# A change to a kernel

A Trainium2 kernel in raw Bass. Each change is traced through the code before it is run; then its result is given, and at the end why.

## The inputs

The reference program's inputs, by name, type and shape:

~~~text
x: float32 [6250, 128]
src: int32 [106250]
dst: int32 [106250]
edge_weight: float32 [106250]
L0_gnn_W1l: float32 [128, 128]
L0_gnn_b1l: float32 [128]
L0_gnn_W1r: float32 [128, 128]
L0_gnn_W2l: float32 [128, 128]
L0_gnn_b2l: float32 [128]
L0_gnn_W2r: float32 [128, 128]
L1_gnn_W_conv: float32 [128, 64]
L1_gnn_b_conv: float32 [64]
L1_gnn_W_lin: float32 [64, 128]
L1_gnn_b_lin: float32 [128]
L2_gnn_W1: float32 [128, 128]
L2_gnn_b1: float32 [128]
L2_gnn_W2: float32 [128, 128]
L2_gnn_b2: float32 [128]
L3_gnn_batch_ptr: int32 [11]
L3_gnn_W: float32 [3, 4, 128, 128]
L3_gnn_bias: float32 [3, 128]
L3_gnn_gamma: float32 [3, 128]
L3_gnn_beta: float32 [3, 128]
~~~

## The kernel

This version passes the check below. Parts that the changes do not touch are left out, as marked.

~~~python
import concourse.bass as bass
from concourse import mybir
from contextlib import ExitStack
F32 = mybir.dt.float32
I32 = mybir.dt.int32
ALU = mybir.AluOpType
ACT = mybir.ActivationFunctionType
P = 128
N, D, E = 6250, 128, 106250
D1 = 64
TILES = -(-N // P)
LAST = N - (TILES - 1) * P
CHUNKS = 832
STEPS = CHUNKS + TILES - 1
# ... lines 15 to 17 left out
NQ = 16
RING = 64
SUB = 8
BATCH = 4
BODY = 16
GT = 7
GROUPS = TILES // GT
PAD_DST = 1 << 20
EPS = 1e-5
HOPS = 3
LAYERS = 3
LINKS = 24
STAGES = 5
assert RING >= NQ + TILES - 1 and STEPS % (BODY) == 0 and CHUNKS % RING == 0 and TILES % GT == 0
C0 = 432
T0 = 25
TEND = 31
WALK = C0 + TEND + 1
WIDE = (TILES - T0) * P
EDGE0 = C0 * P
LANE = (CHUNKS - C0) * P // P
QS = 8
# ... lines 40 to 48 stand in the diff
    ctx = ExitStack()
    with ctx:
        def sb(name, shape, dt=F32):
            return ctx.enter_context(nc.sbuf_tensor(name, shape, dt))
        def pb(name, shape):
# ... lines 54 to 60 stand in the diff
        counts = nc.dram_tensor("counts", (TILES * P, WIDE), F32, kind="Internal").ap()
        weights = nc.dram_tensor("weights", (TILES * P, WIDE), F32, kind="Internal").ap()
        x_kept = nc.dram_tensor("x_kept", (TILES, P, D), F32, kind="Internal").ap().rearrange("t p d -> p t d")
        xres = sb("xres", [P, TILES, D])
        hcur = sb("hcur", [P, TILES, D])
        outacc = xres
        acc = sb("acc", [P, TILES, D])
        degs = sb("degs", [P, TILES, 2])
        rcnt = sb("rcnt", [P, TILES])
        dinv = sb("dinv", [P, 2, TILES])
# ... lines 71 to 76 left out
        flag = sb("flag", [1, 4])
# ... lines 78 to 80 left out
        matrix = sb("matrix", [P, 2, WIDE])
        hrow = sb("hrow", [P, 2, D])
# ... lines 83 to 86 left out
        ring = sb("ring", [P, RING, D])
# ... lines 88 to 90 left out
        zin = zz[:, 0:2 * GT, :]
        zT = zz[:, 2 * GT:4 * GT, :]
        zflat = zz[:, :, :].rearrange("p t d -> p (t d)")[:, 0:WIDE]
        tb = sb("tb", [P, GT, D])
# ... lines 95 to 99 left out
        w0 = sb("w0", [P, 4, D])
        wc = sb("wc", [P, D1])
        wlin = sb("wlin", [D1, D])
        bc = sb("bc", [D1, 1])
        w2 = sb("w2", [P, 2, D])
        w3 = sb("w3", [P, LAYERS * (HOPS + 1), D])
        rows = sb("rows", [P, len(ROWS), D])
        rows3 = sb("rows3", [P, 3, LAYERS, D])
        ident = sb("ident", [P, P])
# ... lines 109 to 124 left out
        tile_f = oflat[0:1, 3584:3584 + STEPS]
# ... lines 126 to 139 left out
        pwide = pb("pwide", [P, WIDE])
        pT = pwide[:, 0:2048]
        pO = pwide[:, 2048:3072]
# ... lines 143 to 147 left out
        landed = [sem(f"landed{q}") for q in range(NQ)]
# ... lines 149 to 155 left out
        lanes_in, p_flag, v_flag, lanes_ready, lane_staged, swept, sweep_ready, merge_ps, x_copied, kept = names(
            "lanes_in p_flag v_flag lanes_ready lane_staged swept sweep_ready merge_ps x_copied kept")
        zeroed_counts, zeroed_weights = ([sem(f"zeroed_{m}{i}") for i in range(2)] for m in ("counts", "weights"))
        acc_final = sem("acc_final")
        v_same = sem("v_same")
        acc_merged = sem("acc_merged")
        scattered = [sem(f"scattered{q}") for q in range(QS)]
        arrived = [sem(f"arrived{q}") for q in range(2)]
        pool_go, pe_go, act_go, dve_go, sp_go = names("pool_go pe_go act_go dve_go sp_go")
# ... lines 165 to 171 stand in the diff
                self.hybrid = hybrid
                self.steps = WALK if hybrid else STEPS
                self.chunks = C0 if hybrid else CHUNKS
            def step(self, a):
                return a * self.steps + (STEP0 + DEG)
            def added(self, a):
                return a * (self.steps + 1) + (ACC0 + DEG + 1)
            def built(self, a):
# ... lines 180 to 189 left out
        def zero(eng, matrix_, zeroed, go):
            def one(s, par):
                eng.dma_start(matrix_[bass.ds(s * P, P), :], zflat).then_inc(zeroed[par], 16)
# ... lines 193 to 199 left out
            eng.wait_ge(zeroed[0], TILES // 2 * 16)
            one(TILES - 1, 0)
        def wait_zeroed(eng, zeroed):
            for par in range(2):
                eng.wait_ge(zeroed[par], (TILES + 1 - par) // 2 * 16)
        def stages(eng, way, stage_of):
            for a in range(STAGES):
                stage_of(way, a, a, None)
# ... lines 208 to 213 stand in the diff
            return kind in (0, 1, "hop1")
        block = ctx.enter_context(nc.Block())
        @block.sync
        def _(sp):
            d, s, w = A["dst"], A["src"], A["edge_weight"]
            sp.wait_ge(v_nat, 3)
            for nat, a in ((dnat_i, d), (snat_i, s), (wnat, w)):
                k6 = 6 * P
# ... lines 222 to 225 left out
            sp.dma_start(xres[:, 0:TILES - 1, :],
                         A["x"][0:(TILES - 1) * P, :].rearrange("(t p) d -> p t d", p=P)).then_inc(in_x, 16)
            sp.dma_start(xres[0:LAST, TILES - 1, :], A["x"][(TILES - 1) * P:N, :]).then_inc(in_x, 16)
            sp.wait_ge(v_nat, 6)
            sp.dma_start(dst_pad.rearrange("(k p) e -> p k e", p=P), dnat).then_inc(pad_out, 16)
            sp.dma_start(wgt_pad.rearrange("(k p) e -> p k e", p=P), wnat).then_inc(pad_out, 16)
            sp.dma_start(src_pad.rearrange("(k p) e -> p k e", p=P), snat).then_inc(pad_out, 16)
            sp.dma_start(first_dst[:, :], d[EDGE0:EDGE0 + 1].rearrange("(p e) -> p e", p=1)).then_inc(lanes_in, 16)
            sp.wait_ge(pad_out, 48)
            for to, pad, by in ((l_dst, dst_pad, 0), (l_dst2, dst_pad, LAP), (l_src, src_pad, 0), (l_wgt, wgt_pad, 0)):
# ... lines 236 to 242 stand in the diff
                def dense(way, a, kind, layer):
                    if way.hybrid:
                        m = weights if layer is not None else counts
                        mv_ = m.rearrange("(s p) n -> p s n", p=P)
                        if kind == 0:
                            for q in range(QS):
                                sp.wait_ge(scattered[q], LAP * 32)
                            sp.wait_ge(x_copied, 16)
                        else:
                            sp.wait_ge(table_done, a * (GROUPS * 16))
# ... lines 253 to 275 stand in the diff
                        sp.dma_start(x_kept, hcur[:, :, :]).then_inc(kept, 16)
                stages(sp, way, dense)
                total = STAGES + LAYERS * HOPS
                sp.wait_ge(tb_ready, total * GROUPS)
                sp.dma_start(xres[:, :, :], x_kept).then_inc(kept, 16)
                for g in range(GROUPS):
                    sp.wait_ge(tb_ready, total * GROUPS + g + 1)
                    lo, hi = g * GT, (g + 1) * GT
                    n = GT if hi < TILES else GT - 1
                    sp.dma_start(out_v[:, lo:lo + n, :], tb[:, 0:n, :]).then_inc(out_done, 16)
                    if n < GT:
                        sp.dma_start(out[(TILES - 1) * P:N, :], tb[0:LAST, GT - 1, :]).then_inc(out_done, 16)
# ... lines 288 to 291 left out
        def _(pool):
# ... lines 293 to 296 left out
            pool.memset(ident[:, :], 0.0).then_inc(g_const, 1)
# ... lines 298 to 307 left out
            def scatter(which, m, rounds, first):
                for par in range(2):
                    before = which * LAP + rounds * 2 + par
                    pool.wait_ge(lane_staged, before + 1)
                    for q in range(QS):
                        if not first or par:
                            pool.wait_ge(scattered[q], before * 16)
                            pool.wait_ge(scattered[(q + 1) % QS], before * 16)
                        pool.sem_inc(pool_go, 1)
                        pool.indirect_dma_start(
                            out=m.rearrange("s (n a) -> (s n) a", a=1),
                            out_offset=bass.IndirectOffsetOnAxis(ap=lane_i[:, par, q:q + 1], axis=0),
# ... lines 320 to 330 left out
            def gather(way, a, kind, layer):
                if kind == 0:
                    pool.wait_ge(v_tabs, 1)
                    pool.wait_ge(x_copied, 16)
                else:
                    pool.wait_ge(table_done, a * (GROUPS * 16))
                    pool.sem_inc(pool_go, 1)
                def lap(it, n, lag=False):
                    for s in range(0, n, SUB):
                        pool.wait_ge(pe_step, way.step(a) + it * RING + (s + SUB - NQ))
                        if s % NQ == 0:
                            pool.wait_ge(idx_staged, a * (way.chunks // NQ) + it * (RING // NQ) + (s // NQ + 1))
                        pool.sem_inc(pool_go, 1)
                        for c in range(s, s + SUB):
# ... lines 345 to 351 stand in the diff
                with pool.Fori(0, laps) as it:
                    lap(it, RING)
                if rest:
                    lap(laps, rest, way.hybrid)
            ways(pool, "pool", whole)
        @block.scalar
        def _(act):
            for i, n in enumerate(SQUARE):
                act.dma_start(wraw[:, i, :], A[n]).then_inc(in_w, 16)
            act.dma_start(wc[:, :], A["L1_gnn_W_conv"]).then_inc(in_w, 16)
            act.dma_start(wlin[:, :], A["L1_gnn_W_lin"]).then_inc(in_w, 16)
            act.dma_start(bc[:, :], A["L1_gnn_b_conv"].rearrange("(n a) -> n a", a=1)).then_inc(in_w, 16)
            act.dma_start(w2[:, 0, :], A["L2_gnn_W1"]).then_inc(in_w, 16)
            act.dma_start(w2[:, 1, :], A["L2_gnn_W2"]).then_inc(in_w, 16)
            act.dma_start(w3[:, :, :], A["L3_gnn_W"].rearrange("l k i o -> i (l k) o")).then_inc(in_w, 16)
# ... lines 367 to 372 left out
            def whole(way):
                if way.hybrid:
# ... lines 375 to 378 left out
                    def stage_round(which, r, par, first):
                        if not first:
                            for q in range(QS):
                                act.wait_ge(scattered[q], (which * LAP + par - 1) * 16 + r * 32)
                            act.sem_inc(act_go, 1)
# ... lines 384 to 386 left out
                        act.activation(lane_v[:, par:par + 1, :], (wgt_v if which else ones_v)[:, this, :],
                                       ACT.Copy).then_inc(lane_staged, 1)
# ... lines 389 to 397 left out
                with act.Fori(0, GROUPS) as g:
                    root(act, g + (3 + LAYERS) * GROUPS)
            def dense(way, a, kind, layer):
                if kind == 0:
                    act.wait_ge(v_tabs, 1)
                    wait_zeroed(act, zeroed_weights)
                def quarter(it, q):
                    act.wait_ge(pe_step, way.step(a) + it * RING + ((q + 1) * NQ - RING))
# ... lines 406 to 423 stand in the diff
                    for j in range(GT):
                        ins = act.activation(zin[:, j, :], acc[:, bass.ds(g * GT + j, 1), :], ACT.Copy,
                                             scale=scale[:, bass.ds(g * GT + j, 1)])
                    if uses_h(kind):
                        ins = act.activation(zin[:, GT:2 * GT, :], (xres if kind == 0 else hcur)[:, bass.ds(g * GT, GT), :],
                                             ACT.Copy)
                    ins.then_inc(z_ready, 1)
                def transposed(g):
                    act.wait_ge(zt_ps, a * GROUPS + g + 1)
                    act.sem_inc(act_go, 1)
                    for lo in range(0, n, 4):
                        hi = min(lo + 4, n)
                        last = act.activation(zT[:, lo:hi, :].rearrange("p t n -> p (t n)"),
                                              pT[:, lo * P:hi * P], ACT.Copy)
                    last.then_inc(zt_ready, 1)
                def hidden(g):
                    if kind == 2:
                        act.wait_ge(h64_ps, g + 1)
                        act.sem_inc(act_go, 1)
                        for lo, hi in ((0, 4), (4, 7)):
                            last = act.activation(zT[0:D1, GT + lo:GT + hi, :].rearrange("p t n -> p (t n)"),
                                                  pT[0:D1, lo * P:hi * P], ACT.Relu, bias=bc[:, :])
                        last.then_inc(h64_ready, 1)
                def norm(g):
                    first = {1: 0, 2: 1, 4: 2}.get(kind)
                    if first is not None:
# ... lines 450 to 462 stand in the diff
                    hidden(g + 1)
                transposed(GROUPS - 1)
                norm(GROUPS - 2)
                hidden(GROUPS - 1)
                norm(GROUPS - 1)
            def root(act, n):
                act.wait_ge(var_ready, n + 1)
                act.sem_inc(act_go, 1)
# ... lines 471 to 473 left out
        def _(pe):
# ... lines 475 to 480 left out
            for s in range(CG):
                n = min(P, STEPS - s * P)
                for k in range(CG):
                    last = pe.matmul(pT[0:n, 1024 + s:1025 + s], ge[:, k, s * P:s * P + n], ones[:, 0:1],
                                     start=(k == 0), stop=(k == CG - 1))
            last.then_inc(p_tabs, 1)
            pe.wait_ge(v_nat, 6)
            for k in range(CG):
                last = pe.transpose(pO[:, k * P:(k + 1) * P], snat[:, k, :], ident[:, :])
            last.then_inc(p_tabs, 1)
            pe.wait_ge(in_w, 16 * (10 + len(ROWS) + 3))
            for i in range(4):
                last = pe.transpose(pstep[0][:, i * P:(i + 1) * P], wraw[:, i, :], ident[:, :])
            last.then_inc(p_tabs, 1)
# ... lines 495 to 497 left out
            for k in range(CG):
                last = pe.transpose(pT[:, k * P:(k + 1) * P], dstep[:, k, :], ident[:, :])
            last.then_inc(p_tabs, 1)
            for k in range(CG):
                last = pe.transpose(pT[:, 1024 + k * P:1024 + (k + 1) * P], wstep[:, k, :], ident[:, :])
            last.then_inc(p_tabs, 1)
# ... lines 504 to 506 left out
            with pe.Fori(0, STEPS // BODY) as it:
                for j in range(BODY):
                    if j % BATCH == 0:
                        pe.wait_ge(hot_ready, it * (BODY // BATCH) + (j // BATCH + 1))
                        pe.sem_inc(pe_go, 1)
                        pe.wait_ge(acc_done, it * BODY + (ACC0 + j - (BATCH - 1)))
                        pe.sem_inc(pe_go, 1)
# ... lines 514 to 517 left out
            def step(way, a, it, j, gathers, lag):
                if j % BATCH == 0:
                    pe.wait_ge(hot_ready, way.built(a) + it * (BODY // BATCH) + (j // BATCH + 1))
                    pe.wait_ge(acc_done, way.added(a) + it * BODY + (j - (BATCH - 1)))
                if gathers:
                    pe.wait_ge(landed[j], (a * (way.chunks // NQ) + it + (0 if lag else 1)) * 16)
                pe.sem_inc(pe_go, 1)
                slot = pe.snap(slots[j], min_val=0, max_val=RING - 1)
                pe.matmul(pstep[j // BATCH % 2][:, j % BATCH * D:(j % BATCH + 1) * D], hot[:, j, :],
                          ring[:, bass.ds(slot, 1), :], start=True, stop=True).then_inc(pe_step, 1)
            def load_slots(it):
# ... lines 529 to 612 stand in the diff
            V = nc.vector
            count = [0]
            def link(ins):
                count[0] += 1
                ins.then_inc(v_chain, 1)
                dve.wait_ge(v_chain, count[0])
            V.memset(xres[:, TILES - 1, :], 0.0)
# ... lines 620 to 622 left out
            V.memset(zflat, 0.0).then_inc(v_nat, 1)
            V.memset(chunk_idx[:, :], 0)
            dve.sem_inc(post_done, 1)
# ... lines 626 to 640 left out
            for k in range(CG):
                last = V.tensor_scalar(ge[:, k, :], step_f, cf[:, k:k + 1], None, ALU.is_ge)
            last.then_inc(p_walk, 1)
            dve.wait_ge(p_tabs, 1)
            half = STEPS // 2
# ... lines 646 to 671 left out
            link(V.tensor_scalar(l_src, l_src, float(PAD_SRC), float(WIDE), ALU.add, ALU.mult))
            link(V.tensor_copy(l_ci, l_dst))
            link(V.tensor_copy(l_si, l_src))
            link(V.tensor_tensor(l_idx, l_ci, l_si, ALU.add))
            dve.sem_inc(lanes_ready, 1)
            dve.wait_ge(p_flag, 1)
            link(V.tensor_copy(flag[:, 0:1], first_dst[:, :]))
            link(V.tensor_scalar(flag[:, 1:2], flag[:, 0:1], float(T0 * P), None, ALU.is_ge))
            link(V.tensor_scalar(flag[:, 2:3], flag[:, 0:1], float((TEND + 1) * P), None, ALU.is_lt))
# ... lines 681 to 688 stand in the diff
            link(V.tensor_tensor(base_col[:, :], number[:, :], chunk_col[:, :], ALU.subtract))
            link(V.tensor_scalar(base_col[:, :], base_col[:, :], float(P), None, ALU.mult))
            dve.wait_ge(walk_dma, 16 * 2 * CG)
            for k in range(CG):
                last = V.tensor_scalar(dstep[:, k, :], dstep[:, k, :], base_col[:, k:k + 1], None, ALU.subtract)
            last.then_inc(v_walk, 1)
            dve.wait_ge(p_tabs, 2)
            V.tensor_copy(src_idx[:, :], pO[:, 0:CG * P])
# ... lines 697 to 710 left out
            def walk_start(weighted):
                for j in range(2 * BATCH):
                    ins = build(0, j, weighted)
                    if j % BATCH == BATCH - 1:
                        ins.then_inc(hot_ready, 1)
            def walk(stepped, added, lo, hi, weighted, to_all, width):
                with dve.Fori(lo, hi) as it:
                    for q in range(0, BODY, 4):
                        dve.load(tiles[q % 8:q % 8 + 4], tile_row[0:1, bass.ds(it * BODY + q, 4)])
                        for j in range(q, q + BATCH):
                            ins = build(it, j + 2 * BATCH, weighted)
                            if j % BATCH == BATCH - 1:
                                ins.then_inc(hot_ready, 1)
                            tile = dve.snap(tiles[j % 8], min_val=0, max_val=TILES - 1)
                            if j == q:
                                dve.wait_ge(pe_step, stepped + it * BODY + (j + BATCH))
                            dve.wait_ge(acc_done, added + it * BODY + (j + 1))
                            dve.sem_inc(dve_go, 1)
                            to = to_all[:, bass.ds(tile, 1), :]
                            c = j % BATCH * width
                            V.tensor_tensor(to, to, pstep[j // BATCH % 2][:, c:c + width].rearrange("p (a d) -> p a d", a=1),
                                            ALU.add).then_inc(acc_done, 1)
                dve.wait_ge(acc_done, added + (hi * BODY + 1))
                dve.sem_inc(dve_go, 1)
# ... lines 735 to 754 left out
            degrees()
            def whole(way):
                if way.hybrid:
                    link(V.tensor_tensor(dst_rel[:, C0:WALK], dst_rel[:, C0:WALK], tail_mask[:, :], ALU.add))
                stages(dve, way, dense)
                final()
            def dense(way, a, kind, layer):
# ... lines 762 to 767 stand in the diff
                if kind in (1, 2, 4, "hop2"):
                    row = rows3[:, 0, bass.ds(layer, 1), :] if kind == "hop2" else rows[:, kind:kind + 1, :]
                    V.tensor_tensor(xres[:, :, :], xres[:, :, :], row.broadcast_to([P, TILES, D]), ALU.add)
                bodies = way.steps // BODY
                walk(way.step(a), way.added(a), 0, MERGE if way.hybrid else bodies, weighted, acc, D)
                if way.hybrid:
                    dve.wait_ge(merge_ps, a + 1)
                    dve.sem_inc(dve_go, 1)
                    V.tensor_tensor(acc[:, T0:TILES, :], acc[:, T0:TILES, :],
# ... lines 777 to 783 stand in the diff
                after = None if kind == 0 else dinv[:, 0, :] if kind in (1, 2, 3) else dinv[:, 1, :]
                def tile(g, j):
                    return bass.ds(g * GT + j, 1)
                def tiles_of(g):
                    return bass.ds(g * GT, GT)
                def passed_on(g):
                    if kind in ("hop1", "hop2"):
                        dve.wait_ge(tb_free, a * GROUPS + g + 1)
                        dve.sem_inc(dve_go, 1)
                        for j in range(GT):
                            ins = V.tensor_scalar(tb[:, j, :], acc[:, tile(g, j), :], scale[:, tile(g, j)],
                                                  after[:, tile(g, j)], ALU.mult, ALU.mult)
                        ins.then_inc(tb_ready, 1)
                def finished(g):
                    G = a * GROUPS + g
                    links = [0]
                    def chained(ins):
                        links[0] += 1
                        ins.then_inc(v_group, 1)
                        dve.wait_ge(v_group, G * LINKS + links[0])
                        dve.sem_inc(dve_go, 1)
                    sl = tiles_of(g)
                    dve.wait_ge(o_ps, G + 1)
                    dve.sem_inc(dve_go, 1)
                    po = pO[:, 0:GT * P].rearrange("p (t d) -> p t d", t=GT)
                    if kind == "hop1":
                        V.tensor_tensor(outacc[:, sl, :], po, hcur[:, sl, :], ALU.add).then_inc(post_done, 1)
                    elif kind == "hop2":
                        V.tensor_tensor(outacc[:, sl, :], outacc[:, sl, :], po, ALU.add).then_inc(post_done, 1)
                    elif kind in (0, 3):
                        chained(V.tensor_tensor(t[:, :, :], po, rows[:, kind:kind + 1, :].broadcast_to([P, GT, D]), ALU.add))
                        dve.sem_inc(post_done, 1)
                        if kind == 0:
                            V.tensor_scalar(hcur[:, sl, :], t[:, :, :], 0.0, None, ALU.max).then_inc(tb_ready, 1)
                        else:
                            for j in range(GT):
                                ins = V.tensor_scalar(acc[:, tile(g, j), :], t[:, j, :], 0.0, after[:, tile(g, j)],
                                                      ALU.max, ALU.mult)
                            ins.then_inc(tb_ready, 1)
                    else:
                        chained(V.tensor_tensor(t[:, :, :], po, (outacc if kind == "hop3" else xres)[:, sl, :], ALU.add))
                        dve.sem_inc(post_done, 1)
                        first = {1: 0, 2: 1, 4: 2}.get(kind)
                        n = first * GROUPS + g if first is not None else (layer + 3) * GROUPS + g
                        if kind == "hop3":
                            moments(n, chained)
                            gamma, beta = (rows3[:, i, bass.ds(layer, 1), :] for i in (1, 2))
                            for j in range(GT):
                                ins = V.scalar_tensor_tensor(t[:, j, :], t[:, j, :], mv[:, j, 0:1], gamma, ALU.subtract, ALU.mult)
                            chained(ins)
                            for j in range(GT):
                                ins = V.scalar_tensor_tensor(t[:, j, :], t[:, j, :], rstd[:, j:j + 1], beta, ALU.mult, ALU.add)
                            chained(ins)
                            V.tensor_scalar(hcur[:, sl, :], t[:, :, :], 0.0, None, ALU.max)
# ... lines 838 to 844 stand in the diff
                        else:
# ... lines 846 to 857 stand in the diff
                    dve.wait_ge(post_done, G + 2)
# ... lines 859 to 867 stand in the diff
            def moments(n, chained):
                for j in range(GT):
                    ins = V.bn_stats(stats[:, j, :], t[:, j, :])
                chained(ins)
                for j in range(GT):
                    ins = V.bn_aggr(mv[:, j, :], stats[:, j, :])
                chained(ins)
# ... lines 875 to 877 left out
                dve.sem_inc(dve_go, 1)
                chained(V.reciprocal(rstd[:, :], sd[:, :]))
            def normalise(n, chained, to):
                moments(n, chained)
                for j in range(GT):
                    ins = V.tensor_scalar(to(j), t[:, j, :], mv[:, j, 0:1], rstd[:, j:j + 1], ALU.subtract, ALU.mult)
                chained(ins)
            def final():
# ... lines 886 to 888 left out
                with dve.Fori(0, GROUPS) as g:
                    G = g + total * GROUPS
                    def chained(ins):
                        start[0] += 1
                        ins.then_inc(v_group, 1)
                        dve.wait_ge(v_group, G * LINKS + start[0])
                        dve.sem_inc(dve_go, 1)
# ... lines 896 to 898 left out
                    dve.sem_inc(dve_go, 1)
# ... lines 900 to 921 left out
~~~

## The check

Each version is built for the chip and then run in the instruction-level simulator with its race detector on. The run must end, and the outputs must be finite and agree with the reference within bounds. A version can fail by a data race, a semaphore race, a deadlock, NaN or inf, wrong values, a read of memory that it has not written, or a refusal by the build. The simulator fills memory that was never written with NaN and refuses most reads of bytes that still belong to an earlier tile.

## Change 1, to the kernel above

~~~diff
--- before.py
+++ after.py
@@ -40,9 +40,11 @@
 LAP = LANE // QS
 PAD_SRC = N + 10
 LAG = 24
-MERGE = 26
-SWEEP = 24
-assert WALK % (BODY) == 0 and C0 % NQ == 0 and WIDE == 3072 and 2 * SWEEP + 1 == TILES and LANE % QS == 0
+FAST = 16
+SWEEP = 20
+MERGE = 22
+EARLY = {0: 23, 1: 24, 2: 25}
+assert WALK % (BODY) == 0 and C0 % NQ == 0 and WIDE == 3072 and FAST // 4 * 10 + (SWEEP - FAST) * 2 + 1 == TILES and LANE % QS == 0
 ROWS = ["L0_gnn_b1l", "L0_gnn_b2l", "L1_gnn_b_lin", "L2_gnn_b1", "L2_gnn_b2"]
 SQUARE = ["L0_gnn_W1l", "L0_gnn_W1r", "L0_gnn_W2l", "L0_gnn_W2r"]
 def program(nc, A, out):
@@ -54,7 +56,7 @@
             return ctx.enter_context(nc.psum_tensor(name, shape, F32))
         def sem(name):
             return ctx.enter_context(nc.semaphore(name))
-        table = nc.dram_tensor("table", (TILES * P, D), F32, kind="Internal").ap()
+        tables = [nc.dram_tensor(f"table{i}", (TILES * P, D), F32, kind="Internal").ap() for i in range(2)]
         dst_pad = nc.dram_tensor("dst_pad", (CG * P, P), F32, kind="Internal").ap()
         wgt_pad = nc.dram_tensor("wgt_pad", (CG * P, P), F32, kind="Internal").ap()
         src_pad = nc.dram_tensor("src_pad", (CG * P, P), F32, kind="Internal").ap()
@@ -165,7 +167,7 @@
         DEG = STEPS
         ACC0 = BATCH
         STEP0 = RING
-        table_v = table.rearrange("(t p) d -> p t d", p=P)
+        tables_v = [table.rearrange("(t p) d -> p t d", p=P) for table in tables]
         out_v = out[0:(TILES - 1) * P, :].rearrange("(t p) d -> p t d", p=P)
         class Way:
             def __init__(self, hybrid):
@@ -208,6 +210,10 @@
             with eng.Fori(0, LAYERS) as layer:
                 for k in range(HOPS):
                     stage_of(way, layer * HOPS + (STAGES + k), "hop" + str(k + 1), layer)
+        def reads(kind):
+            return kind % 2 if isinstance(kind, int) else int(kind[3]) % 2
+        def writes(kind):
+            return 1 - reads(kind) if kind != "hop3" else reads(kind)
         def scale_of(kind):
             return rcnt[:, :] if kind in (0, 1) else dinv[:, 0, :] if kind in (2, 3, 4) else dinv[:, 1, :]
         def uses_h(kind):
@@ -236,7 +242,7 @@
                 flat_pad = pad.rearrange("c e -> (c e)")
                 sp.dma_start(to, flat_pad[EDGE0 + by:EDGE0 + by + LANE * P].rearrange("(p t) -> p t", p=P)).then_inc(lanes_in, 16)
             sp.wait_ge(in_x, 32)
-            sp.dma_start(table_v, xres[:, :, :]).then_inc(x_copied, 16)
+            sp.dma_start(tables_v[0], xres[:, :, :]).then_inc(x_copied, 16)
             wait_zeroed(sp, zeroed_counts)
             zero(sp, weights, zeroed_weights, sp_go)
             def whole(way):
@@ -253,23 +259,26 @@
                             sp.sem_inc(sp_go, 1)
                         def load(s, slot):
                             sp.dma_start(matrix[:, slot, :], mv_[:, bass.ds(s, 1), :]).then_inc(arrived[slot], 16)
-                            sp.dma_start(hrow[:, slot, :], table_v[:, bass.ds(s, 1), :]).then_inc(arrived[slot], 16)
+                            sp.dma_start(hrow[:, slot, :], tables_v[reads(kind)][:, bass.ds(s, 1), :]).then_inc(arrived[slot], 16)
                         load(0, 0)
                         load(1, 1)
-                        with sp.Fori(0, SWEEP - 1) as it:
+                        with sp.Fori(0, TILES // 2 - 1) as it:
                             for s in (2, 3):
                                 sp.wait_ge(swept, a * TILES + it * 2 + (s - 1))
                                 sp.sem_inc(sp_go, 1)
                                 load(it * 2 + s, s % 2)
-                        sp.wait_ge(swept, a * TILES + (2 * SWEEP - 1))
+                        sp.wait_ge(swept, a * TILES + (TILES - 2))
                         sp.sem_inc(sp_go, 1)
-                        load(2 * SWEEP, 0)
+                        load(TILES - 1, 0)
+                    if kind == "hop3":
+                        sp.wait_ge(acc_final, a * (len(EARLY) + 1) + (len(EARLY) + 1))
+                        sp.sem_inc(sp_go, 1)
                     with sp.Fori(0, GROUPS) as g:
                         sp.wait_ge(tb_ready, a * GROUPS + g + 1)
                         sp.sem_inc(sp_go, 1)
-                        rows_ = {0: hcur, 1: acc, 2: acc, 3: acc}.get(kind)
+                        rows_ = {0: hcur, 1: acc, 2: acc, 3: acc, "hop3": acc}.get(kind)
                         rows_ = tb[:, :, :] if rows_ is None else rows_[:, bass.ds(g * GT, GT), :]
-                        sp.dma_start(table_v[:, bass.ds(g * GT, GT), :], rows_).then_inc(table_done, 16)
+                        sp.dma_start(tables_v[writes(kind)][:, bass.ds(g * GT, GT), :], rows_).then_inc(table_done, 16)
                         sp.wait_ge(table_done, (a * GROUPS + g + 1) * 16)
                         sp.sem_inc(tb_free, 1)
                     if kind == 4:
@@ -345,7 +354,7 @@
                             if lag and c >= NQ:
                                 pool.wait_ge(landed[c % NQ], (a * (way.chunks // NQ) + it * (RING // NQ) + c // NQ) * 16)
                                 pool.sem_inc(pool_go, 1)
-                            pool.indirect_dma_start(out=ring[:, c, :], out_offset=None, in_=table[:, :],
+                            pool.indirect_dma_start(out=ring[:, c, :], out_offset=None, in_=tables[reads(kind)][:, :],
                                                     in_offset=bass.IndirectOffsetOnAxis(ap=stage[:, c:c + 1], axis=0)
                                                     ).then_inc(landed[c % NQ], 16)
                 laps, rest = divmod(way.chunks, RING)
@@ -406,18 +415,23 @@
                     act.sem_inc(act_go, 1)
                     act.activation(stage[:, q * NQ:(q + 1) * NQ], src_idx[:, bass.ds(it * RING + q * NQ, NQ)],
                                    ACT.Copy).then_inc(idx_staged, 1)
-                laps, rest = divmod(way.chunks, RING)
-                with act.Fori(0, laps) as it:
-                    for q in range(RING // NQ):
-                        quarter(it, q)
-                for q in range(rest // NQ):
-                    quarter(laps, q)
+                quarters = RING // NQ
                 if way.hybrid:
-                    act.wait_ge(swept, a * TILES + TILES)
-                    act.sem_inc(act_go, 1)
-                    for b in range(0, WIDE, 512):
-                        last = act.activation(zflat[:, b:b + 512], pwide[:, b:b + 512], ACT.Copy)
-                    last.then_inc(sweep_ready, 1)
+                    with act.Fori(0, SWEEP // quarters) as it:
+                        for q in range(quarters):
+                            quarter(it, q)
+                    for k in range(SWEEP, C0 // NQ):
+                        if k == SWEEP + quarters - 1:
+                            act.wait_ge(swept, a * TILES + TILES)
+                            act.sem_inc(act_go, 1)
+                            for b in range(0, WIDE, 512):
+                                last = act.activation(zflat[:, b:b + 512], pwide[:, b:b + 512], ACT.Copy)
+                            last.then_inc(sweep_ready, 1)
+                        quarter(k // quarters, k % quarters)
+                else:
+                    with act.Fori(0, way.chunks // RING) as it:
+                        for q in range(quarters):
+                            quarter(it, q)
                 n = 2 * GT if uses_h(kind) else GT
                 scale = scale_of(kind)
                 def scaled(g):
@@ -450,13 +464,22 @@
                         root(act, first * GROUPS + g)
                     if kind == "hop3":
                         root(act, (layer + 3) * GROUPS + g)
-                act.wait_ge(acc_final, a + 1)
-                act.sem_inc(act_go, 1)
-                scaled(0)
-                transposed(0)
-                scaled(1)
-                hidden(0)
-                with act.Fori(0, GROUPS - 2) as g:
+                def final_sums(count):
+                    act.wait_ge(acc_final, a * (len(EARLY) + 1) + count)
+                    act.sem_inc(act_go, 1)
+                lo = len(EARLY) if way.hybrid else 0
+                for g in range(lo):
+                    final_sums(g + 1)
+                    scaled(g)
+                    transposed(g)
+                    hidden(g)
+                    norm(g)
+                final_sums(len(EARLY) + 1)
+                scaled(lo)
+                transposed(lo)
+                scaled(lo + 1)
+                hidden(lo)
+                with act.Fori(lo, GROUPS - 2) as g:
                     transposed(g + 1)
                     scaled(g + 2)
                     norm(g)
@@ -529,84 +552,97 @@
                 for q in range(0, BODY, 4):
                     pe.load(slots[q:q + 4], slot_row[0:1, bass.ds(it * (BODY) + q, 4)])
             def walk(way, a, gathers, lo, hi, lag=False):
+                if lo >= hi:
+                    return
                 with pe.Fori(lo, hi) as it:
                     load_slots(it)
                     for j in range(BODY):
                         step(way, a, it, j, gathers, lag)
-            def both(way, a, it, last):
-                load_slots(it)
+            def both(way, a, first, bodies, half, count, last=False):
                 done = 0
-                for m in range(12):
-                    b = m % 6
+                for m in range(6 * count):
+                    b, k = m % 6, m // 6
                     if b == 0:
-                        slot = 1 - m // 6
-                        times = a * SWEEP + it + 1 if slot else a * (SWEEP + 1) + it + 2
+                        slot = 1 - k % 2
+                        times = a * (TILES // 2) + half + (k // 2 + 1) if slot else a * (TILES // 2 + 1) + half + (k // 2 + 2)
                         pe.wait_ge(arrived[slot], times * 32)
                         pe.sem_inc(pe_go, 1)
                     mm = pe.matmul(pwide[:, b * 512:(b + 1) * 512], hrow[:, slot, :],
-                                   matrix[:, slot, b * 512:(b + 1) * 512], start=False, stop=last and m >= 6)
+                                   matrix[:, slot, b * 512:(b + 1) * 512], start=False, stop=last and k == count - 1)
                     if b == 5:
                         mm.then_inc(swept, 1)
-                    while done < (m + 1) * 16 // 12:
-                        step(way, a, it, done, True, False)
+                    while done < (m + 1) * BODY * bodies // (6 * count):
+                        if done % BODY == 0:
+                            load_slots(first + done // BODY)
+                        step(way, a, first + done // BODY, done % BODY, True, False)
                         done += 1
             def dense(way, a, kind, layer):
                 if way.hybrid:
                     pe.wait_ge(post_done, a * GROUPS + 1)
-                    pe.wait_ge(arrived[0], (a * (SWEEP + 1) + 1) * 32)
+                    pe.wait_ge(arrived[0], (a * (TILES // 2 + 1) + 1) * 32)
                     pe.sem_inc(pe_go, 1)
                     for b in range(6):
                         mm = pe.matmul(pwide[:, b * 512:(b + 1) * 512], hrow[:, 0, :],
                                        matrix[:, 0, b * 512:(b + 1) * 512], start=True, stop=False)
                     mm.then_inc(swept, 1)
-                    with pe.Fori(0, SWEEP - 1) as it:
-                        both(way, a, it, False)
-                    both(way, a, SWEEP - 1, True)
-                    walk(way, a, True, LAG, MERGE - 1, True)
+                    with pe.Fori(0, FAST // 4) as it:
+                        both(way, a, it * 4, 4, it * 5, 10)
+                    with pe.Fori(FAST, SWEEP - 1) as it:
+                        both(way, a, it, 1, it + (FAST // 4 * 5 - FAST), 2)
+                    both(way, a, SWEEP - 1, 1, TILES // 2 - 1, 2, last=True)
+                    walk(way, a, True, SWEEP, MERGE - 1)
                     pe.wait_ge(sweep_ready, a + 1)
                     pe.sem_inc(pe_go, 1)
                     for j in range(TILES - T0):
                         mm = pe.transpose(pwide[:, j * P:(j + 1) * P], zflat[:, j * P:(j + 1) * P], ident[:, :])
                     mm.then_inc(merge_ps, 1)
-                    walk(way, a, True, MERGE - 1, C0 // NQ + 1, True)
+                    at = MERGE - 1
+                    for g, bodies in EARLY.items():
+                        walk(way, a, True, at, min(bodies, LAG))
+                        walk(way, a, True, max(at, LAG), bodies, lag=True)
+                        group(way, a, kind, layer, g)
+                        at = bodies
+                    walk(way, a, True, at, C0 // NQ + 1, lag=True)
                     walk(way, a, False, C0 // NQ + 1, WALK // NQ)
                 else:
                     walk(way, a, True, 0, CHUNKS // NQ)
                     walk(way, a, False, CHUNKS // NQ, STEPS // NQ)
+                with pe.Fori(len(EARLY) if way.hybrid else 0, GROUPS) as g:
+                    group(way, a, kind, layer, g)
+            def group(way, a, kind, layer, g):
                 n = 2 * GT if uses_h(kind) else GT
-                with pe.Fori(0, GROUPS) as g:
-                    pe.wait_ge(z_ready, a * GROUPS + g + 1)
+                pe.wait_ge(z_ready, a * GROUPS + g + 1)
+                pe.sem_inc(pe_go, 1)
+                for j in range(n):
+                    last = pe.transpose(pT[:, j * P:(j + 1) * P], zin[:, j, :], ident[:, :])
+                last.then_inc(zt_ps, 1)
+                pe.wait_ge(zt_ready, a * GROUPS + g + 1)
+                pe.wait_ge(post_done, a * GROUPS + g + 1)
+                pe.sem_inc(pe_go, 1)
+                if kind == 2:
+                    zf = zT[:, 0:GT, :].rearrange("p t n -> p (t n)")
+                    for lo, hi in ((0, 512), (512, GT * P)):
+                        last = pe.matmul(pT[0:D1, lo:hi], wc[:, :], zf[:, lo:hi], start=True, stop=True)
+                    last.then_inc(h64_ps, 1)
+                    pe.wait_ge(h64_ready, g + 1)
                     pe.sem_inc(pe_go, 1)
-                    for j in range(n):
-                        last = pe.transpose(pT[:, j * P:(j + 1) * P], zin[:, j, :], ident[:, :])
-                    last.then_inc(zt_ps, 1)
-                    pe.wait_ge(zt_ready, a * GROUPS + g + 1)
-                    pe.wait_ge(post_done, a * GROUPS + g + 1)
-                    pe.sem_inc(pe_go, 1)
-                    if kind == 2:
-                        zf = zT[:, 0:GT, :].rearrange("p t n -> p (t n)")
-                        for lo, hi in ((0, 512), (512, GT * P)):
-                            last = pe.matmul(pT[0:D1, lo:hi], wc[:, :], zf[:, lo:hi], start=True, stop=True)
-                        last.then_inc(h64_ps, 1)
-                        pe.wait_ge(h64_ready, g + 1)
-                        pe.sem_inc(pe_go, 1)
-                    for j in range(GT):
-                        o = pO[:, j * P:(j + 1) * P]
-                        z, h = zT[:, j, :], zT[:, GT + j, :]
-                        if kind in (0, 1):
-                            last = pe.matmul(o, z, w0[:, 2 * kind, :], start=True, stop=False)
-                            last = pe.matmul(o, h, w0[:, 2 * kind + 1, :], start=False, stop=True)
-                        elif kind == 2:
-                            last = pe.matmul(o, zT[0:D1, GT + j, :], wlin[:, :], start=True, stop=True)
-                        elif kind in (3, 4):
-                            last = pe.matmul(o, z, w2[:, kind - 3, :], start=True, stop=True)
-                        else:
-                            k = int(kind[3])
-                            if k == 1:
-                                pe.matmul(o, h, w3[:, bass.ds(layer * (HOPS + 1), 1), :], start=True, stop=False)
-                            last = pe.matmul(o, z, w3[:, bass.ds(layer * (HOPS + 1) + k, 1), :],
-                                             start=(k != 1), stop=True)
-                    last.then_inc(o_ps, 1)
+                for j in range(GT):
+                    o = pO[:, j * P:(j + 1) * P]
+                    z, h = zT[:, j, :], zT[:, GT + j, :]
+                    if kind in (0, 1):
+                        last = pe.matmul(o, z, w0[:, 2 * kind, :], start=True, stop=False)
+                        last = pe.matmul(o, h, w0[:, 2 * kind + 1, :], start=False, stop=True)
+                    elif kind == 2:
+                        last = pe.matmul(o, zT[0:D1, GT + j, :], wlin[:, :], start=True, stop=True)
+                    elif kind in (3, 4):
+                        last = pe.matmul(o, z, w2[:, kind - 3, :], start=True, stop=True)
+                    else:
+                        k = int(kind[3])
+                        if k == 1:
+                            pe.matmul(o, h, w3[:, bass.ds(layer * (HOPS + 1), 1), :], start=True, stop=False)
+                        last = pe.matmul(o, z, w3[:, bass.ds(layer * (HOPS + 1) + k, 1), :],
+                                         start=(k != 1), stop=True)
+                last.then_inc(o_ps, 1)
             ways(pe, "pe", lambda way: stages(pe, way, dense))
         @block.vector
         def _(dve):
@@ -681,8 +717,9 @@
             link(V.tensor_scalar(flag[:, 3:4], pstep[1][0:1, 0:1], 0.5, None, ALU.is_lt))
             link(V.tensor_tensor(flag[:, 1:2], flag[:, 1:2], flag[:, 2:3], ALU.mult))
             link(V.tensor_tensor(flag[:, 1:2], flag[:, 1:2], flag[:, 3:4], ALU.mult))
-            link(V.tensor_scalar(flag[:, 2:3], tile_f[:, LAG * BODY:LAG * BODY + 1], float(BODY), None, ALU.is_ge))
-            link(V.tensor_tensor(flag[:, 1:2], flag[:, 1:2], flag[:, 2:3], ALU.mult))
+            for body, tile in [(LAG, BODY)] + [(b, (g + 1) * GT) for g, b in EARLY.items()]:
+                link(V.tensor_scalar(flag[:, 2:3], tile_f[:, body * BODY:body * BODY + 1], float(tile), None, ALU.is_ge))
+                link(V.tensor_tensor(flag[:, 1:2], flag[:, 1:2], flag[:, 2:3], ALU.mult))
             link(V.memset(flag_i[:, :], 0))
             link(V.tensor_copy(flag_i[:, 0:1], flag[:, 1:2]))
             dve.sem_inc(v_flag, 1)
@@ -762,6 +799,9 @@
                 if kind in (2, 3, 4):
                     dve.sem_inc(acc_done, 1)
                 else:
+                    if kind == "hop1":
+                        dve.wait_ge(table_done, a * (GROUPS * 16))
+                        dve.sem_inc(dve_go, 1)
                     V.memset(acc[:, :, :], 0.0).then_inc(acc_done, 1)
                 weighted = layer is not None
                 walk_start(weighted)
@@ -777,7 +817,6 @@
                                     pwide[:, :].rearrange("p (t d) -> p t d", d=D), ALU.add).then_inc(acc_merged, 1)
                     dve.wait_ge(acc_merged, a + 1)
                     dve.sem_inc(dve_go, 1)
-                    walk(way.step(a), way.added(a), MERGE, bodies, weighted, acc, D)
                 if kind == "hop1":
                     dve.wait_ge(kept, 16)
                 scale = scale_of(kind)
@@ -838,7 +877,11 @@
                         else:
                             new = hcur if kind == 4 else xres
                             normalise(n, chained, lambda j: new[:, tile(g, j), :])
-                        if kind in (1, 2):
+                        if kind == "hop3":
+                            for j in range(GT):
+                                ins = V.tensor_scalar(acc[:, tile(g, j), :], t[:, j, :], 0.0, after[:, tile(g, j)],
+                                                      ALU.max, ALU.mult)
+                        elif kind in (1, 2):
                             for j in range(GT):
                                 ins = V.tensor_scalar(acc[:, tile(g, j), :], new[:, tile(g, j), :],
                                                       after[:, tile(g, j)], None, ALU.mult)
@@ -846,12 +889,8 @@
                             dve.wait_ge(tb_free, G + 1)
                             dve.sem_inc(dve_go, 1)
                             for j in range(GT):
-                                if kind == "hop3":
-                                    ins = V.tensor_scalar(tb[:, j, :], t[:, j, :], 0.0, after[:, tile(g, j)],
-                                                          ALU.max, ALU.mult)
-                                else:
-                                    ins = V.tensor_scalar(tb[:, j, :], new[:, tile(g, j), :], after[:, tile(g, j)],
-                                                          None, ALU.mult)
+                                ins = V.tensor_scalar(tb[:, j, :], new[:, tile(g, j), :], after[:, tile(g, j)],
+                                                      None, ALU.mult)
                         ins.then_inc(tb_ready, 1)
                     if kind not in ("hop1", "hop2"):
                         dve.wait_ge(tb_ready, G + 1)
@@ -859,9 +898,19 @@
                     dve.sem_inc(dve_go, 1)
                     dve.sem_inc(v_group, LINKS - links[0])
                     assert links[0] < LINKS
-                dve.sem_inc(acc_final, 1)
-                passed_on(0)
-                with dve.Fori(0, GROUPS - 1) as g:
+                lo, at = 0, MERGE
+                if way.hybrid:
+                    for g, upto in EARLY.items():
+                        walk(way.step(a), way.added(a), at, upto, weighted, acc, D)
+                        dve.sem_inc(acc_final, 1)
+                        passed_on(g)
+                        finished(g)
+                        at = upto
+                    walk(way.step(a), way.added(a), at, bodies, weighted, acc, D)
+                    lo = len(EARLY)
+                dve.sem_inc(acc_final, len(EARLY) + 1 - lo)
+                passed_on(lo)
+                with dve.Fori(lo, GROUPS - 1) as g:
                     passed_on(g + 1)
                     finished(g)
                 finished(GROUPS - 1)
~~~

### Trace

1. Hunks in order.
- Constants: `FAST`=16, `SWEEP`=20, `MERGE`=22, `EARLY`={0:23, 1:24, 2:25}, new assert.
- DRAM: one `table` becomes `tables[0..1]`, with views `tables_v`.
- `reads(kind)` and `writes(kind)` choose the table.
- SP: the x copy goes to `tables_v[0]`; loads use `TILES // 2`; "hop3" gains an `acc_final` wait and takes rows from `acc`.
- Pool: the gather reads `tables[reads(kind)]`.
- ACT: the `pwide` to `zflat` copy moves among the quarters; early groups are added; `acc_final` counts four per stage.
- PE: `both` takes several bodies; `group` is split out and called early.
- DVE: more flag tests, a `table_done` wait in "hop1", `walk` cut at `EARLY`, "hop3" output into `acc`.

2. Assert and sweep counts. 16//4*10 + 4*2 + 1 = 49 = `TILES`. PE does one opening sweep, then four trips of 10, three trips of 2 (`Fori(16, 19)`) and a last 2: 1+40+6+2 = 49. `half` runs 0, 5, 10, 15, then `it + 4` = 20, 21, 22, then 23. With a=0, the first trip has k=0 on slot 1 at times 1, k=1 on slot 0 at times 2, k=9 on slot 0 at 0+4+2 = 6; the next trip opens slot 1 at 6. The last has slot 1 at 24 and slot 0 at 25. SP loads slot 1 for s=1..47 odd (24 times) and slot 0 for s=0..48 even (25 times). The counts agree, per-stage multipliers 24 and 25 included.

3. Does SP overwrite a slot in use? `swept` is waited to `it*2 + (s - 1)`: s=2 waits 1, s=47 (it=22, s=3) waits 46, s=48 waits `TILES - 2` = 47. Each needs sweep s-2 finished, the slot's last reader.

4. Steps within `both`. For count 10, bodies 4, `(m + 1) * 64 // 60` reaches 64 at m=59, and `load_slots` runs at done = 0, 16, 32, 48 with bodies `it*4 + 0..3`. Sixteen bodies, then 16, 17, 18, then 19: 20 = `SWEEP`. `stop` is set only for the final sweep. The steps write `pstep`, the sweeps `pwide`, which are separate PSUM tensors.

5. ACT ordering: can the moved copy starve PE? Quarters 0..22 are issued before the `swept` wait at k=23. Quarter 22 waits for step 23*16-64 = 304, that is 19 bodies. PE needs bodies 0..19 for the sweep and body 20 before `sweep_ready`, so quarters up to 20 suffice. The chain closes.

6. Early stall: PE runs bodies 21 and 22, then `group(0)` waits `z_ready`. ACT must first pass quarter 26, which waits 27*16-64 = 368 steps = 23 bodies. PE has issued exactly 23 bodies by then, so the wait is met with no slack. Body 22 needs hot tiles: DVE's walk to 22 builds eight steps ahead, and its walk(22, 23) builds the rest after `merge_ps`. PE transposes before body 21, needing only ACT, so DVE's wait for body 21 is met too. No cycle.

7. `walk` splits on PE: g=0 gives (21, 23), the lag part (24, 23) returns; g=1 gives (23, 24), lag (24, 24) returns; g=2 gives (24, 24) nothing, then lag (24, 25). Then (25, 28) lag and (28, 29). Body 23 is waited without lag: its gather belongs to the full laps (6*64 = 384 chunks) and needs 368 steps, already done. Body 27 with lag waits `landed` at 27, so all gathers have landed by the end.

8. Are early sums final? Group 0 covers tiles 0..6; the new flag tests require `tile_f` at step 368 ≥ 7, at 384 ≥ 14, at 400 ≥ 21. Each rests on the walk's tile order, which `LAG` already uses. A failed test sends the run to the other way. DVE's `walk` ends with `acc_done` at `added + (hi * BODY + 1)`, before `sem_inc(acc_final, 1)`. The merge touches tiles 25 and up, earlier still.

9. PSUM reuse: `pT` and `pO` lie inside `pwide`. Could `group(0)` write while DVE merges? PE waits `z_ready`, ACT waits `acc_final`, and DVE raises it after `acc_merged`. The PSUM page says two engines on one bank and quadrant collide. During early groups PE writes `pT` only after the previous `zt_ready` and, for kind 2, `h64_ready`; `pO` (column 2048, a fresh bank) only after `post_done`. Walk steps use `pstep`.

10. `zflat` against `zin` and `zT`. ACT writes `zin` after `acc_final`, which follows `merge_ps`, raised by the last transpose reading `zflat`. PE matmuls complete in program order, so the earlier transposes are done. The next stage's `zflat` copy follows `swept`, after all matmuls on `zT`.

11. Which table is read and written? Kind 0 reads 0, writes 1; 1 reads 1, writes 0; 2: 0 to 1; 3: 1 to 0; 4: 0 to 1; hop1: 1 to 0; hop2: 0 to 1; hop3 reads 1 and writes 1; the next layer's hop1 reads 1. Consistent. Table 1's first write in stage 0 covers all seven groups, 49 tiles, so the row `PAD_SRC` = 6260 is written before any read. An early write goes to the table last read in the stage before, whose gathers landed before its walk ended.

12. hop3 writes the table it reads. SP waits `acc_final` at a*4+4, raised after DVE's last walk; that needs every PE step, so every gather (step 7) and every `hrow` load. The other way raises `len(EARLY) + 1 - 0` = 4 at once, so counts stay even across ways. DVE does not block on SP in hop3: its output goes to `acc`, and `tb_ready` is its own wait.

13. hop3's `acc` is then read by the table DMA. Does the next memset race? The new `table_done` wait at `a * (GROUPS * 16)` stands before hop1's `V.memset(acc...)`. SP's table writes depend on nothing in hop1, so no cycle. Kinds 2 to 4 add into `acc` only after gathers that follow `table_done`. Early `acc` writes in group g and later walk adds touch disjoint tiles, by the step 8 tests.

14. `tb`: `passed_on(g)` and kind 4 wait `tb_free`; SP raises it once per group for every kind, hop3 included. Its SP order has only `tb_ready` and SP's own `table_done` wait ahead of it in hop1, hop2 and 4, after loads that are finished before the merge. `passed_on` runs 0, 1, 2, 3, then g+1 from 4: each once.

15. ACT and PE loops after the early part: ACT does scaled(3), transposed(3), scaled(4), hidden(3), loop g=3, 4, then the tail for 5 and 6. PE `Fori(3, 7)`; DVE loop 3..5 and `finished(6)`. All seven groups match. `norm(g)` in the early loop waits `var_ready`, raised by DVE in `finished(g)` after `o_ps`, which PE raises first.

16. Operand overwrites in early groups: kind 0 writes `hcur` while ACT reads `xres`; kind 1 writes `xres` while ACT reads `hcur`; hop1 writes `xres`, after the `kept` wait; hop3 writes `hcur`, unread by ACT in that stage. Whether `t` or the statistics buffers share bytes with `hot` or `ring` lies in left-out lines.

17. Weighing. No fault was found. The riskiest new access is hop3's in-place table write, closed by SP's `acc_final` wait; next is the exact fit of 368 steps between ACT's last quarter and `group(0)`. The remaining doubt is hidden aliasing. The forecast is that the version passes.

Verdict before the run: it passes the check (chance of passing: 80 in 100).

### Result

The version passed the check.

## Why change 1 passed

A near version failed with a data race:

~~~text
RaceCondition: Single-core race (core 0)
WRITE(matrix) without proper synchronization with prior op READ(matrix) which is PE instruction #2828, but this WRITE is only synchronized with PE instructions through #2827. The current op is SDMA packets on HWDGE queue of SP (qSPDynamicHW) engines 0,1,2,3,4,5,6,7,8,9,10,11,12,13,14,15 (#174 on engine 0).
Prior Instruction I-14916 :  PE Matmult out=[dt.float32@pwide_set:[[3072, 128], [1, 512]]] in=[dt.float32@matrix_set:[[6144, 128], [1, 512]], dt.float32@hrow_set:[[256, 128], [1, 128]]] start_tensor_calc=True stop_tensor_calc=False tile_size=(128, 128) tile_position=(0, 0) 
[cut]
~~~

From that version to this one:

~~~diff
--- before.py
+++ after.py
@@ -580,5 +580,5 @@
                 if way.hybrid:
                     pe.wait_ge(post_done, a * GROUPS + 1)
-                    pe.wait_ge(arrived[0], (a * (SWEEP + 1) + 1) * 32)
+                    pe.wait_ge(arrived[0], (a * (TILES // 2 + 1) + 1) * 32)
                     pe.sem_inc(pe_go, 1)
                     for b in range(6):
~~~

The opening sweep of each stage is easiest to break, since this change gives `SWEEP` a new meaning. PE reads `hrow[:, 0, :]` and `matrix[:, 0, ...]` there with `start=True`. The line that holds it is `pe.wait_ge(arrived[0], (a * (TILES // 2 + 1) + 1) * 32)`.

By the code, SP loads slot 0 for s = 0, 2, ..., 48: 25 loads a stage, two DMAs of 16 each, so 25*32 = 800. Stage 1's first load completes at 26*32 = 832, which is what the line asks for.

The near version keeps `a * (SWEEP + 1) + 1` with `SWEEP = 20`. At a=1 that is 22*32 = 704, already met by stage 0's 800. `post_done` at a*7+1 = 8 does not replace it: DVE can raise that before the last group's table write, on which SP's stage-1 load waits. PE may therefore read slot 0 before the new load.

The message fits: SP's WRITE(matrix) is ordered only through PE #2827, and the offending READ, #2828, is a matmul into `pwide` with `start_tensor_calc=True`, the opening sweep's flag. The stage is likely a=1; the message names neither stage nor slot. The rule, that a slot's write and its read need an order, comes from the message. The old `SWEEP = 24` made `SWEEP + 1` equal 25.

The trace in hindsight. The forecast was right. Step 2 decided most of it by counting 24 and 25 loads a stage, but it checked the multipliers in `both` and never quoted the opening wait in `dense`, where the near version broke. Step 3 guards the other direction, a load over a slot still being read.

Step 11 is false where it says an early write goes to "the table last read in the stage before": kind 0 has no stage before, and after hop3, which reads table 1, hop1 writes table 0, last read two stages earlier in hop2. The conclusion stands.

Step 16 left aliasing of `t` and the statistics buffers to left-out lines. The pass shows the race detector raised nothing there, and that the exact fit at 368 steps in step 6 did not deadlock. The chip was not run.

To carry over. When a constant that counted buffer loads is given a new meaning, recompute every semaphore threshold built from it at the second stage (a=1), including the wait before the opening use, against the increments one stage really makes.
